# A change to a kernel

A Trainium2 kernel in raw Bass. Each change is traced through the code before it is run; then its result is given, and at the end why.

## The inputs

From the reference program:

~~~python
kernel_name = 'mk_adj_resnorm_d2_adj_512_573718'
_drawn_inputs = setup_inputs
def setup_inputs(seed: int = 0):
    np.random.seed(seed)
    _w = jnp.asarray
    def _rec_inputs():
        import jax
        import jax.numpy as jnp
        _gk = jax.random.key(seed)
        x = -0.000929 + 1 * jax.random.normal(jax.random.fold_in(_gk, 1), (64, 256, 512), jnp.float32)
        _a = jax.random.bernoulli(jax.random.fold_in(_gk, 2), 0.125, (256, 256))
        adj = _a.astype(jnp.int32)
        return x, adj
    x, adj = _rec_inputs()
    def _L0_gnn_setup():
        import jax, jax.numpy as jnp
        import numpy as np
        B, K, DIN, DOUT = (32, 64, 512, 512)
        key = jax.random.key(seed)
        k1, k2, k3, k4 = jax.random.split(key, 4)
        x = jax.random.normal(k1, (B, K, DIN), dtype=jnp.float32)
        adj = jax.random.randint(k2, (K, K), 0, 2, dtype=jnp.int32)
        W = jax.random.normal(k3, (DOUT, 2 * DIN), dtype=jnp.float32) * 0.02
        b = jax.random.normal(k4, (DOUT,), dtype=jnp.float32) * 0.02
        return {'x': x, 'adj': adj, 'W': W, 'b': b}
    _L0_gnn_all = _L0_gnn_setup()
    _L0_gnn_in = {k: v for k, v in _L0_gnn_all.items() if k in ('W', 'b', )}
    del _L0_gnn_all
    def _L1_gnn_setup():
        import jax, jax.numpy as jnp
        import numpy as np
        D_MODEL = 512
        NUM_HEADS = 8
        D_HEAD = D_MODEL // NUM_HEADS
        B, N = (4, 2048)
        key = jax.random.key(seed)
        ks = jax.random.split(key, 10)
        s = 1.0 / np.sqrt(D_MODEL)
        inp = {'h': jax.random.normal(ks[0], (B, N, D_MODEL), dtype=jnp.float32), 'adj': jax.random.randint(ks[1], (N, N), 0, 2, dtype=jnp.int32), 'Wq': jax.random.uniform(ks[2], (D_MODEL, D_MODEL), jnp.float32, -s, s), 'bq': jax.random.uniform(ks[3], (D_MODEL,), jnp.float32, -s, s), 'Wk': jax.random.uniform(ks[4], (D_MODEL, D_MODEL), jnp.float32, -s, s), 'bk': jax.random.uniform(ks[5], (D_MODEL,), jnp.float32, -s, s), 'Wv': jax.random.uniform(ks[6], (D_MODEL, D_MODEL), jnp.float32, -s, s), 'bv': jax.random.uniform(ks[7], (D_MODEL,), jnp.float32, -s, s), 'Wo': jax.random.uniform(ks[8], (D_MODEL, D_MODEL), jnp.float32, -s, s), 'bo': jax.random.uniform(ks[9], (D_MODEL,), jnp.float32, -s, s)}
        return inp
    _L1_gnn_all = _L1_gnn_setup()
    _L1_gnn_in = {k: v for k, v in _L1_gnn_all.items() if k in ('Wq', 'bq', 'Wk', 'bk', 'Wv', 'bv', 'Wo', 'bo', )}
    del _L1_gnn_all
    return {
        "x": x,
        "adj": adj,
        "L0_gnn_W": _L0_gnn_in["W"],
        "L0_gnn_b": _L0_gnn_in["b"],
        "L1_gnn_Wq": _L1_gnn_in["Wq"],
        "L1_gnn_bq": _L1_gnn_in["bq"],
        "L1_gnn_Wk": _L1_gnn_in["Wk"],
        "L1_gnn_bk": _L1_gnn_in["bk"],
        "L1_gnn_Wv": _L1_gnn_in["Wv"],
        "L1_gnn_bv": _L1_gnn_in["bv"],
        "L1_gnn_Wo": _L1_gnn_in["Wo"],
        "L1_gnn_bo": _L1_gnn_in["bo"],
    }
def setup_inputs(seed=0):
    import zlib
    import numpy as np
    out = dict(_drawn_inputs(seed))
    spreads = {}
    factors = {'L1_gnn_Wq': 2.745,
     'L1_gnn_bq': 8.0,
     'L1_gnn_Wk': 2.742,
     'L1_gnn_bk': 8.0,
     'L1_gnn_bv': 3.887}
    for name, (base, spread) in spreads.items():
        noise = np.random.default_rng([zlib.crc32(name.encode()), seed]).standard_normal(out[name].shape)
        drawn = base * np.exp(spread * noise) if base else spread * noise
        out[name] = jnp.asarray(drawn.astype(out[name].dtype))
    for name, factor in factors.items():
        out[name] = (out[name] * factor).astype(out[name].dtype)
    return out
~~~

## The kernel

This version passes the check below. Parts that the changes do not touch are left out, as marked.

~~~python
from contextlib import ExitStack
import concourse.bass as bass
from concourse import mybir
F32 = mybir.dt.float32
F32R = mybir.dt.float32r
I32 = mybir.dt.int32
ALU = mybir.AluOpType
ACT = mybir.ActivationFunctionType
AX_X = mybir.AxisListType.X
P = 128
HEADS = 8
EPS = 1e-5
MASKED = -3.0e38
MAX_FLOOR = -1.0e37
WEIGHTS = ("wj", "wi", "wq", "wk", "wv", "wo")
def build(nc, x, xT, adj, adjT, w0T, b0, wqT, wkT, wvT, woT, bq, bk, bv, bo, out):
    B, N, D = x.shape
    DH = D // HEADS
    R = N // P
    C = D // P
    G = HEADS // 2
    HALF = P // 2
    SCALE = float(DH) ** -0.5
# ... lines 24 to 30 left out
    with ExitStack() as ctx:
        def sb(name, shape, dt=F32):
            return ctx.enter_context(nc.sbuf_tensor(name, shape, dt))
        def sem(name):
            return ctx.enter_context(nc.semaphore(name))
        def bank(name):
            return ctx.enter_context(nc.psum_tensor(name, [P, 512], F32))
# ... lines 38 to 48 left out
        bq_cols = sb("bq_cols", [P, C])
        bk_cols = sb("bk_cols", [P, C])
# ... lines 51 to 58 left out
        hb = sb("hb", [P, 2, R, D])
        hT_hi = sb("hT_hi", [P, C, N], F32R)
        hT_lo = sb("hT_lo", [P, C, N], F32R)
        q_both = sb("q_both", [P, HEADS, N], F32R)
        k_twice = sb("k_twice", [P, HEADS, N], F32R)
        k_lo = sb("k_lo", [P, C, N], F32R)
        v_both = sb("v_both", [P, R, HEADS, 2 * DH], F32R)
        probs = sb("probs", [P, 2, 2, R, N])
        pT_hi = sb("pT_hi", [P, 2, R, N], F32R)
        pT_lo = sb("pT_lo", [P, 2, R, N], F32R)
# ... lines 69 to 85 left out
        adj_f = h[:, 0, :]
        b0_rows = h[:, 1, :]
        proj = [bank(f"proj{i}") for i in range(3)]
        score = [bank(f"score{i}") for i in range(2)]
        pt = [bank(f"pt{i}") for i in range(2)]
        av = bank("av")
        BANK = {"mj": (0, 1), "mi": (2, 0), "agg": (1, 2), "y": (0, 1), "hT": (2, 0),
                "q": (1, 2), "k": (0, 1), "v": (2, 1)}
# ... lines 94 to 96 left out
        zeroed, ident_ready = sem("zeroed"), sem("ident_ready")
        adj_ready, deg_ready, deg_b0_ready = sem("adj_ready"), sem("deg_ready"), sem("deg_b0_ready")
        xT_loaded, x_loaded, out_stored = sem("xT_loaded"), sem("x_loaded"), sem("out_stored")
        k_copied = [sem("k_copied0"), sem("k_copied1")]
        norm_odd_done = sem("norm_odd_done")
        xT_hi_done, xT_split = sem("xT_hi_done"), sem("xT_split")
        xb_ready, hb_ready, o_split = sem("xb_ready"), sem("hb_ready"), sem("o_split")
        done = {k: sem(f"{k}_done") for k in BANK}
        score_done, pt_done, av_done = sem("score_done"), sem("pt_done"), sem("av_done")
        hi = {k: sem(f"{k}_hi_done") for k in ("mj", "hT", "q", "k", "v")}
        exp_done, norm_even_done, pt_hi_done = sem("exp_done"), sem("norm_even_done"), sem("pt_hi_done")
        o_part_done, o_hi_done = sem("o_part_done"), sem("o_hi_done")
        read = {k: sem(f"{k}_read") for k in BANK}
        max_done, bias_done, inv_done = sem("max_done"), sem("bias_done"), sem("inv_done")
        pt_read, av_read = sem("pt_read"), sem("av_read")
# ... lines 112 to 126 left out
        def _(sp):
            def load_xT(n):
                sp.dma_start(xT_raw[:, :, :], xT_cols[n, :, :, :]).then_inc(xT_loaded, 16)
            def load_x(n):
                sp.dma_start(xb[:, :, :], x_rows[n, :, :, :]).then_inc(x_loaded, 16)
            def store(b, parity):
                sp.wait_ge(normed["out"], R * (b + 1))
                sp.dma_start(out_rows[b, :, :, :], hb[:, parity, :, :]).then_inc(out_stored, 16)
            def copy_k(n, half):
                sp.wait_ge(hi["k"], 2 * n + half + 1)
                for i in range(2):
                    heads = slice(4 * half + i, 4 * half + i + 3, 2)
                    sp.dma_start(k_twice[(1 - i) * HALF:(2 - i) * HALF, heads, :].bitcast(F32),
                                 k_twice[i * HALF:(i + 1) * HALF, heads, :].bitcast(F32)).then_inc(k_copied[half], 16)
            def step(b, parity, y_=True, ahead=True):
                if ahead:
                    sp.wait_ge(xT_split, b + 2)
                    load_xT(b + 2)
                sp.wait_ge(read["mi"], R * (b + 1))
                load_x(b + 1)
                copy_k(b + 1, 0)
                copy_k(b + 1, 1)
                if y_:
                    store(b - 1, 1 - parity)
            def load_weight(i):
                if i >= 2:
                    sp.wait_ge(w_split, i - 1)
                sp.dma_start(stage_of(i), w_dram[WEIGHTS[i]].rearrange("(c p) o -> p c o",
                                                                       p=P)).then_inc(w_loaded[WEIGHTS[i]], 16)
# ... lines 156 to 170 left out
            sp.dma_start(bq_cols[:, :], bq).then_inc(bias_loaded, 16)
            sp.dma_start(bk_cols[:, :], bk).then_inc(bias_loaded, 16)
            sp.dma_start(bv_cols[:, :], bv).then_inc(bias_loaded, 16)
            load_weight(4)
            load_weight(5)
            copy_k(0, 0)
            copy_k(0, 1)
            steps(sp, step, lambda b: store(b - 1, 0))
            store(B - 1, (B - 1) % 2)
            sp.wait_ge(out_stored, 16 * B)
        @block.gpsimd
        def _(pool):
# ... lines 183 to 189 left out
            def normalise_odd(b, g):
                pool.wait_ge(inv_done, G * b + g + 1)
                pool.tensor_tensor(probs[:, g % 2, 1, :, :], probs[:, g % 2, 1, :, :],
                                   row_inv[:, g % 2, R:2 * R].unsqueeze(2).to_broadcast([P, R, N]),
                                   ALU.mult).then_inc(norm_odd_done, 1)
# ... lines 195 to 201 left out
            def residual(n, parity, stored):
                pool.wait_ge(normed["h"], R * (n + 1))
                if stored:
                    pool.wait_ge(out_stored, 16 * (n - 1))
                for r in range(R):
                    last = pool.tensor_tensor(hb[:, parity, r, :], h[:, r, :], bo_rows[:, :], ALU.add)
                last.then_inc(hb_ready, 1)
            def root(which, n):
                pool.wait_ge(aggr_done[which], R * n + R)
                pool.tensor_tensor(var_eps[which][:, :], mean_var[which][:, :, 1], eps_cols[:, :],
                                   ALU.add).then_inc(var_eps_done[which], 1)
                pool.wait_ge(var_eps_done[which], n + 1)
                pool.tensor_tensor(rstd[which][:, :], var_eps[which][:, :], power_cols[:, :],
                                   ALU.pow).then_inc(rstd_done[which], 1)
            def split_o(b, g):
                pool.wait_ge(o_hi_done, G * b + g + 1)
                pool.tensor_tensor(oT_lo[:, g, :], oT[:, :], oT_hi[:, g, :].bitcast(F32),
                                   ALU.subtract).then_inc(o_split, 1)
# ... lines 220 to 237 left out
            def step(b, parity, y_=True, ahead=True):
                n = b + 1
                add_bias(n)
                normalise_odd(b, 0)
                root("h", n)
                normalise_odd(b, 1)
                normalise_odd(b, 2)
                if ahead: xT_high(b + 2)
                if ahead: split_xT(b + 2)
                split_o(b, 0)
                normalise_odd(b, 3)
                if y_: root("out", b - 1)
                split_o(b, 1)
                split_o(b, 2)
                residual(n, 1 - parity, stored=y_)
                split_o(b, 3)
            def last_step(b):
                normalise_odd(b, 0)
                normalise_odd(b, 1)
                normalise_odd(b, 2)
                split_o(b, 0)
                normalise_odd(b, 3)
                root("out", b - 1)
                split_o(b, 1)
                split_o(b, 2)
                split_o(b, 3)
            steps(pool, step, last_step)
            root("out", B - 1)
        @block.tensor
        def _(pe):
# ... lines 268 to 288 left out
            def mi(n, r, first=False):
                if first and r == 0:
                    pe.wait_ge(w_split, 2)
                if r == 1:
                    pe.wait_ge(read["mj"], R * n + 1)
                rows_times_w("mi", r, xT_hi, xT_lo, "wi")
# ... lines 295 to 352 left out
            def k(n, half, first=False):
                if first:
                    pe.wait_ge(w_split, 4)
                if half == 1:
                    pe.wait_ge(read["q"], 2 * n + 1)
                cols_of("k", n, half, "wk")
# ... lines 359 to 363 left out
                else:
                    pe.wait_ge(read["k"], 2 * n + 2)
                rows_times_w("v", r, hT_hi, hT_lo, "wv")
            def scores(b, g, first=False):
                pe.wait_ge(read["q"], 2 * b + g // 2 + 1)
                pe.wait_ge(read["k"], 2 * b + g // 2 + 1)
                pe.wait_ge(k_copied[g // 2], 32 * (b + 1))
                if not (first and g == 0):
                    pe.wait_ge(max_done, 2 * (G * b + g))
                blocks = [(i, r) for i in range(2) for r in range(R)]
                for i, r in blocks:
                    head = 2 * g + i
                    pe.matmul(score[i][:, r * N:(r + 1) * N], q_both[:, head, r * P:(r + 1) * P],
                              k_twice[:, head, :], start=(r == 0), stop=False, skip_group_check=True)
                for i, r in [(i, r) for r in range(R) for i in range(2)]:
                    head, home = 2 * g + i, slice(i * HALF, (i + 1) * HALF)
                    last = pe.matmul(score[i][:, r * N:(r + 1) * N], q_both[home, head, r * P:(r + 1) * P],
                                     k_lo[home, g, :], start=False, stop=True, skip_group_check=True)
                    if r == R - 1:
                        last.then_inc(score_done, 1)
            def transpose_p(b, g, i, first=False):
                pe.wait_ge((norm_even_done, norm_odd_done)[i], G * b + g + 1)
                if not (first and g == 0):
                    pe.wait_ge(pt_read, 2 * (G * b + g) + i - 1)
                dst = pt[i][:, :].rearrange("p (k q) -> p k q", k=R)
                for kt in range(R):
                    for r in range(R):
                        last = pe.transpose(dst[:, kt, r * P:(r + 1) * P],
# ... lines 392 to 405 left out
            def step(b, parity, y_=True, ahead=True):
                n = b + 1
                mj(n, 0)
                scores(b, 0, not y_)
                mj(n, 1)
                mi(n, 0)
                scores(b, 1)
                mi(n, 1)
                aggregate(n, 0)
                aggregate(n, 1)
                transpose_p(b, 0, 0, not y_)
                transpose_p(b, 0, 1, not y_)
                scores(b, 2)
                if y_: y(b - 1, 0)
                if y_: y(b - 1, 1)
                transpose_h(n, 0)
                transpose_h(n, 1)
                scores(b, 3)
                transpose_p(b, 1, 0)
                transpose_p(b, 1, 1)
                attend(b, 0, not y_)
                q(n, 0)
                q(n, 1)
                transpose_p(b, 2, 0)
                transpose_p(b, 2, 1)
                attend(b, 1)
                k(n, 0)
                k(n, 1)
                transpose_p(b, 3, 0)
                attend(b, 2)
                transpose_p(b, 3, 1)
                v(n, 0)
                v(n, 1)
                attend(b, 3)
            for r in range(R):
                mj(0, r, first=True)
            for r in range(R):
# ... lines 443 to 452 left out
            for r in range(R):
                v(0, r, first=True)
            pe.wait_ge(w_split, len(WEIGHTS))
            def last_step(b):
                scores(b, 0)
                scores(b, 1)
                transpose_p(b, 0, 0)
                transpose_p(b, 0, 1)
                scores(b, 2)
                y(b - 1, 0, tail=True)
                scores(b, 3)
                transpose_p(b, 1, 0)
                transpose_p(b, 1, 1)
                attend(b, 0)
                y(b - 1, 1, tail=True)
                transpose_p(b, 2, 0)
                attend(b, 1)
                transpose_p(b, 2, 1)
                attend(b, 2)
                transpose_p(b, 3, 0)
# ... lines 473 to 477 left out
        def _(act):
# ... lines 479 to 481 left out
            def mj_high(n, r):
                copy_hi("mj", n, r, mj_hi[:, r, :], proj[BANK["mj"][r]][:, :])
            def hT_high(n, half):
                copy_hi("hT", n, half, hT_hi[:, 2 * half:2 * half + 2, :],
                        proj[BANK["hT"][half]][:, :].rearrange("p (c n) -> p c n", c=2))
            def v_high(n, r):
                if r == 0 and not (type(n) is int and n == 0):
                    act.wait_ge(av_done, G * n)
                copy_hi("v", n, r, v_both[:, r, :, 0:DH],
                        proj[BANK["v"][r]][:, :].rearrange("p (h d) -> p h d", h=HEADS))
            def heads_used(n, half):
                if not (type(n) is int and n == 0):
                    act.wait_ge(score_done, 2 * G * (n - 1) + G * (half + 1))
            def q_high(n, half):
                heads_used(n, half)
                act.wait_ge(done["q"], 2 * n + half + 1)
                for c in range(2):
                    t = 2 * half + c
                    src = proj[BANK["q"][half]][:, c * N:(c + 1) * N]
                    for i in range(2):
                        home = slice(i * HALF, (i + 1) * HALF)
                        last = nc.scalar.activation(q_both[home, 2 * t + i, :], src[home, :], ACT.Identity,
                                                    bias=bq_cols[home, t:t + 1])
                last.then_inc(hi["q"], 1)
            def k_high(n, half):
                heads_used(n, half)
                act.wait_ge(done["k"], 2 * n + half + 1)
                for c in range(2):
                    t = 2 * half + c
                    src = proj[BANK["k"][half]][:, c * N:(c + 1) * N]
                    for i in range(2):
                        home = slice(i * HALF, (i + 1) * HALF)
                        last = nc.scalar.activation(k_twice[home, 2 * t + i, :], src[home, :], ACT.Identity,
                                                    bias=bk_cols[home, t:t + 1])
                last.then_inc(hi["k"], 1)
            def exponentials(b, g):
                act.wait_ge(bias_done, G * b + g + 1)
                for i in range(2):
                    for r in range(R):
# ... lines 521 to 525 left out
            def normalise_even(b, g):
                act.wait_ge(inv_done, G * b + g + 1)
                for r in range(R):
                    e = probs[:, g % 2, 0, r, :]
                    last = nc.scalar.activation(e, e, ACT.Copy, scale=row_inv[:, g % 2, r:r + 1])
                last.then_inc(norm_even_done, 1)
            def pt_high(b, g, i, first=False):
                act.wait_ge(pt_done, 2 * (G * b + g) + i + 1)
                if i == 0 and not (first and g == 0):
                    act.wait_ge(av_done, G * b + g)
                nc.scalar.copy(pT_hi[:, i, :, :],
                               pt[i][:, :].rearrange("p (k q) -> p k q", k=R)).then_inc(pt_hi_done, 1)
            def o_low_part(b, g, first=False):
                act.wait_ge(av_done, G * b + g + 1)
                if not (first and g == 0):
                    act.wait_ge(av_read, G * b + g)
                nc.scalar.copy(o_part[:, :, :],
                               av[HALF:P, :].rearrange("p (i n) -> p i n", i=2)).then_inc(o_part_done, 1)
            def o_high(b, g, first=False):
                act.wait_ge(av_read, G * b + g + 1)
                if g == 0 and not first:
                    act.wait_ge(done["y"], R * b)
                nc.scalar.copy(oT_hi[:, g, :], oT[:, :]).then_inc(o_hi_done, 1)
            def step(b, parity, y_=True, ahead=True):
                n = b + 1
                mj_high(n, 0)
                exponentials(b, 0)
                mj_high(n, 1)
                normalise_even(b, 0)
                exponentials(b, 1)
                pt_high(b, 0, 0, not y_)
                normalise_even(b, 1)
                pt_high(b, 0, 1, not y_)
                exponentials(b, 2)
                hT_high(n, 0)
                hT_high(n, 1)
                normalise_even(b, 2)
                pt_high(b, 1, 0)
                pt_high(b, 1, 1)
                o_low_part(b, 0, not y_)
                exponentials(b, 3)
                q_high(n, 0)
                q_high(n, 1)
                o_high(b, 0, not y_)
                o_low_part(b, 1)
                pt_high(b, 2, 0)
                pt_high(b, 2, 1)
                normalise_even(b, 3)
                k_high(n, 0)
                k_high(n, 1)
                o_high(b, 1)
                pt_high(b, 3, 0)
                pt_high(b, 3, 1)
                o_low_part(b, 2)
                v_high(n, 0)
                v_high(n, 1)
                o_high(b, 2)
                o_low_part(b, 3)
                o_high(b, 3)
            def split_weight(i):
                act.wait_ge(w_loaded[WEIGHTS[i]], 16)
                nc.scalar.copy(w_hi[WEIGHTS[i]][:, :, :], stage_of(i)).then_inc(w_hi_done, 1)
            split_weight(0)
# ... lines 589 to 603 left out
            def last_step(b):
# ... lines 605 to 607 left out
                pt_high(b, 0, 0)
                pt_high(b, 0, 1)
                normalise_even(b, 1)
                exponentials(b, 2)
                normalise_even(b, 2)
                pt_high(b, 1, 0)
                pt_high(b, 1, 1)
                o_low_part(b, 0)
                exponentials(b, 3)
                o_high(b, 0)
                o_low_part(b, 1)
                pt_high(b, 2, 0)
                pt_high(b, 2, 1)
                o_high(b, 1)
                normalise_even(b, 3)
                o_low_part(b, 2)
                pt_high(b, 3, 0)
# ... lines 625 to 630 left out
        def _(dve):
            V = nc.vector
# ... lines 633 to 635 left out
            def mj_low(n, r):
                low("mj", n, r, mj_lo[:, r, :], proj[BANK["mj"][r]][:, :], mj_hi[:, r, :])
            def hT_low(n, half):
                cs = slice(2 * half, 2 * half + 2)
                low("hT", n, half, hT_lo[:, cs, :],
                    proj[BANK["hT"][half]][:, :].rearrange("p (c n) -> p c n", c=2), hT_hi[:, cs, :])
            def v_low(n, r):
                low("v", n, r, v_both[:, r, :, DH:2 * DH],
                    proj[BANK["v"][r]][:, :].rearrange("p (h d) -> p h d", h=HEADS), v_both[:, r, :, 0:DH])
            def biased_low(kind, n, half, bias, high, dst):
                dve.wait_ge(hi[kind], 2 * n + half + 1)
                for c in range(2):
                    t = 2 * half + c
                    src = proj[BANK[kind][half]][:, c * N:(c + 1) * N]
                    for i in range(2):
                        home = slice(i * HALF, (i + 1) * HALF)
                        last = V.scalar_tensor_tensor(
                            out=dst(t, i), in0=src[home, :], scalar=bias[home, t:t + 1],
                            in1=high[home, 2 * t + i, :].bitcast(F32), op0=ALU.add, op1=ALU.subtract)
                last.then_inc(read[kind], 1)
            def q_low(n, half):
                biased_low("q", n, half, bq_cols, q_both,
                           lambda t, i: q_both[(1 - i) * HALF:(2 - i) * HALF, 2 * t + i, :])
            def k_low_half(n, half):
                biased_low("k", n, half, bk_cols, k_twice,
                           lambda t, i: k_lo[i * HALF:(i + 1) * HALF, t, :])
            def maxima(b, g, first=False):
                for i in range(2):
                    dve.wait_ge(score_done, 2 * (G * b + g) + i + 1)
                    if i == 0 and not (first and g < 2):
                        dve.wait_ge(pt_done, 2 * (G * b + g) - 2)
                    dve.nop(nofuse=True)
                    for r in range(R):
                        s = R * i + r
                        last = V.tensor_tensor_reduce(
                            out=probs[:, g % 2, i, r, :], in0=score[i][:, r * N:(r + 1) * N],
                            in1=mask_add[:, r, :], scale=1.0, scalar=MASKED, op0=ALU.add, op1=ALU.max,
                            accum_out=row_max[:, g % 2, s:s + 1])
                    last.then_inc(max_done, 1)
                dve.wait_ge(max_done, 2 * (G * b + g) + 2)
                V.tensor_scalar(exp_bias[:, g % 2, :], row_max[:, g % 2, :], MAX_FLOOR, -SCALE,
                                ALU.max, ALU.mult).then_inc(bias_done, 1)
            def inverse_sums(b, g):
                dve.wait_ge(exp_done, G * b + g + 1)
                V.reciprocal(row_inv[:, g % 2, :], row_sum[:, g % 2, :]).then_inc(inv_done, 1)
            def pt_low(b, g, i):
                dve.wait_ge(pt_hi_done, 2 * (G * b + g) + i + 1)
                V.tensor_tensor(pT_lo[:, i, :, :], pt[i][:, :].rearrange("p (k q) -> p k q", k=R),
                                pT_hi[:, i, :, :].bitcast(F32), ALU.subtract).then_inc(pt_read, 1)
            def o_sum(b, g, first=False):
                dve.wait_ge(o_part_done, G * b + g + 1)
                if not (first and g == 0):
# ... lines 688 to 701 left out
            def agg_sum(n, r):
                dve.wait_ge(done["agg"], R * n + r + 1)
                dve.wait_ge(read["mi"], R * n + r + 1)
                V.tensor_tensor(h[:, r, :], proj[BANK["agg"][r]][:, :], h[:, r, :],
                                ALU.add).then_inc(read["agg"], 1)
            def y_sum(b, r, parity):
                dve.wait_ge(done["y"], R * b + r + 1)
                dve.wait_ge(hb_ready, b + 1)
                V.tensor_tensor(hb[:, parity, r, :], proj[BANK["y"][r]][:, :], hb[:, parity, r, :],
                                ALU.add).then_inc(read["y"], 1)
            h_row = lambda r: h[:, r, :]
            hb_row = [lambda r: hb[:, 0, r, :], lambda r: hb[:, 1, r, :]]
            def norm_stats(which, n, r, summed, row):
                dve.wait_ge(summed, R * n + r + 1)
                V.bn_stats(stats[which][:, r, :], row(r)).then_inc(stats_done[which], 1)
            def norm_mean(which, n):
                dve.wait_ge(stats_done[which], R * n + R)
                dve.nop(nofuse=True)
                for r in range(R):
                    V.bn_aggr(mean_var[which][:, r, :], stats[which][:, r, :]).then_inc(aggr_done[which], 1)
            def norm_apply(which, n, row):
                dve.wait_ge(rstd_done[which], n + 1)
                for r in range(R):
                    V.tensor_scalar(row(r), row(r), mean_var[which][:, r, 0:1], rstd[which][:, r:r + 1],
                                    ALU.subtract, ALU.mult).then_inc(normed[which], 1)
            def step(b, parity, y_=True, ahead=True):
                n, other = b + 1, 1 - parity
                maxima(b, 0, not y_)
                mj_low(n, 0)
                mi_sum(n, 0)
                mj_low(n, 1)
                inverse_sums(b, 0)
                maxima(b, 1, not y_)
                mi_sum(n, 1)
                agg_sum(n, 0)
                agg_sum(n, 1)
                norm_stats("h", n, 0, read["agg"], h_row)
                norm_stats("h", n, 1, read["agg"], h_row)
                inverse_sums(b, 1)
                norm_mean("h", n)
                maxima(b, 2)
                norm_apply("h", n, h_row)
                if y_: y_sum(b - 1, 0, other)
                pt_low(b, 0, 0)
                pt_low(b, 0, 1)
                if y_: y_sum(b - 1, 1, other)
                inverse_sums(b, 2)
                hT_low(n, 0)
                hT_low(n, 1)
                maxima(b, 3)
                if y_: norm_stats("out", b - 1, 0, read["y"], hb_row[other])
                pt_low(b, 1, 0)
                pt_low(b, 1, 1)
                o_sum(b, 0, not y_)
                inverse_sums(b, 3)
                if y_: norm_stats("out", b - 1, 1, read["y"], hb_row[other])
                q_low(n, 0)
                q_low(n, 1)
                o_sum(b, 1)
                pt_low(b, 2, 0)
                pt_low(b, 2, 1)
                if y_: norm_mean("out", b - 1)
                k_low_half(n, 0)
                k_low_half(n, 1)
                pt_low(b, 3, 0)
                o_sum(b, 2)
                pt_low(b, 3, 1)
                if y_: norm_apply("out", b - 1, hb_row[other])
                v_low(n, 0)
                v_low(n, 1)
                o_sum(b, 3)
            def split_weight(i):
                dve.wait_ge(w_hi_done, i + 1)
                V.tensor_tensor(w_lo[WEIGHTS[i]][:, :, :], stage_of(i), w_hi[WEIGHTS[i]][:, :, :].bitcast(F32),
                                ALU.subtract).then_inc(w_split, 1)
            split_weight(0)
            split_weight(1)
# ... lines 779 to 811 left out
            def last_step(b):
                maxima(b, 0)
                inverse_sums(b, 0)
                maxima(b, 1)
                inverse_sums(b, 1)
                maxima(b, 2)
                pt_low(b, 0, 0)
                pt_low(b, 0, 1)
                y_sum(b - 1, 0, 0)
                inverse_sums(b, 2)
                maxima(b, 3)
                pt_low(b, 1, 0)
                pt_low(b, 1, 1)
                o_sum(b, 0)
                norm_stats("out", b - 1, 0, read["y"], hb_row[0])
                y_sum(b - 1, 1, 0)
                inverse_sums(b, 3)
                norm_stats("out", b - 1, 1, read["y"], hb_row[0])
                norm_mean("out", b - 1)
                o_sum(b, 1)
                pt_low(b, 2, 0)
                pt_low(b, 2, 1)
                norm_apply("out", b - 1, hb_row[0])
                o_sum(b, 2)
                pt_low(b, 3, 0)
                pt_low(b, 3, 1)
                o_sum(b, 3)
            steps(dve, step, last_step)
            for r in range(R):
                y_sum(B - 1, r, 1)
# ... lines 842 to 844 left out
def kernel(**inputs):
# ... lines 846 to 863 left out
    for name, a in laid_out.items():
        a = np.ascontiguousarray(a)
        arrays[f"in_{name}"] = a
        args.append(nc.dram_tensor(f"in_{name}", a.shape, mybir.dt.from_np(a.dtype), kind="ExternalInput").ap())
    args.append(nc.dram_tensor("out_0", x.shape, F32, kind="ExternalOutput").ap())
# ... lines 869 to 872 left out
~~~

## The check

Each version is built for the chip and then run in the instruction-level simulator with its race detector on. The run must end, and the outputs must be finite and agree with the reference within bounds. A version can fail by a data race, a semaphore race, a deadlock, NaN or inf, wrong values, a read of memory that it has not written, or a refusal by the build. The simulator fills memory that was never written with NaN and refuses most reads of bytes that still belong to an earlier tile.

## Change 1, to the kernel above

~~~diff
--- before.py
+++ after.py
@@ -59,8 +59,9 @@
         hb = sb("hb", [P, 2, R, D])
         hT_hi = sb("hT_hi", [P, C, N], F32R)
         hT_lo = sb("hT_lo", [P, C, N], F32R)
-        q_both = sb("q_both", [P, HEADS, N], F32R)
-        k_twice = sb("k_twice", [P, HEADS, N], F32R)
+        q_hi = sb("q_hi", [P, C, N], F32R)
+        q_lo = sb("q_lo", [P, C, N], F32R)
+        k_hi = sb("k_hi", [P, C, N], F32R)
         k_lo = sb("k_lo", [P, C, N], F32R)
         v_both = sb("v_both", [P, R, HEADS, 2 * DH], F32R)
         probs = sb("probs", [P, 2, 2, R, N])
@@ -86,8 +87,7 @@
         adj_f = h[:, 0, :]
         b0_rows = h[:, 1, :]
         proj = [bank(f"proj{i}") for i in range(3)]
-        score = [bank(f"score{i}") for i in range(2)]
-        pt = [bank(f"pt{i}") for i in range(2)]
+        attn = [bank(f"attn{i}") for i in range(4)]
         av = bank("av")
         BANK = {"mj": (0, 1), "mi": (2, 0), "agg": (1, 2), "y": (0, 1), "hT": (2, 0),
                 "q": (1, 2), "k": (0, 1), "v": (2, 1)}
@@ -97,7 +97,6 @@
         zeroed, ident_ready = sem("zeroed"), sem("ident_ready")
         adj_ready, deg_ready, deg_b0_ready = sem("adj_ready"), sem("deg_ready"), sem("deg_b0_ready")
         xT_loaded, x_loaded, out_stored = sem("xT_loaded"), sem("x_loaded"), sem("out_stored")
-        k_copied = [sem("k_copied0"), sem("k_copied1")]
         norm_odd_done = sem("norm_odd_done")
         xT_hi_done, xT_split = sem("xT_hi_done"), sem("xT_split")
         xb_ready, hb_ready, o_split = sem("xb_ready"), sem("hb_ready"), sem("o_split")
@@ -132,20 +131,12 @@
             def store(b, parity):
                 sp.wait_ge(normed["out"], R * (b + 1))
                 sp.dma_start(out_rows[b, :, :, :], hb[:, parity, :, :]).then_inc(out_stored, 16)
-            def copy_k(n, half):
-                sp.wait_ge(hi["k"], 2 * n + half + 1)
-                for i in range(2):
-                    heads = slice(4 * half + i, 4 * half + i + 3, 2)
-                    sp.dma_start(k_twice[(1 - i) * HALF:(2 - i) * HALF, heads, :].bitcast(F32),
-                                 k_twice[i * HALF:(i + 1) * HALF, heads, :].bitcast(F32)).then_inc(k_copied[half], 16)
             def step(b, parity, y_=True, ahead=True):
                 if ahead:
                     sp.wait_ge(xT_split, b + 2)
                     load_xT(b + 2)
                 sp.wait_ge(read["mi"], R * (b + 1))
                 load_x(b + 1)
-                copy_k(b + 1, 0)
-                copy_k(b + 1, 1)
                 if y_:
                     store(b - 1, 1 - parity)
             def load_weight(i):
@@ -173,8 +164,6 @@
             sp.dma_start(bv_cols[:, :], bv).then_inc(bias_loaded, 16)
             load_weight(4)
             load_weight(5)
-            copy_k(0, 0)
-            copy_k(0, 1)
             steps(sp, step, lambda b: store(b - 1, 0))
             store(B - 1, (B - 1) % 2)
             sp.wait_ge(out_stored, 16 * B)
@@ -239,27 +228,27 @@
                 n = b + 1
                 add_bias(n)
                 normalise_odd(b, 0)
+                normalise_odd(b, 1)
                 root("h", n)
-                normalise_odd(b, 1)
-                normalise_odd(b, 2)
                 if ahead: xT_high(b + 2)
                 if ahead: split_xT(b + 2)
                 split_o(b, 0)
+                split_o(b, 1)
+                normalise_odd(b, 2)
                 normalise_odd(b, 3)
                 if y_: root("out", b - 1)
-                split_o(b, 1)
                 split_o(b, 2)
                 residual(n, 1 - parity, stored=y_)
                 split_o(b, 3)
             def last_step(b):
                 normalise_odd(b, 0)
                 normalise_odd(b, 1)
+                split_o(b, 0)
+                split_o(b, 1)
                 normalise_odd(b, 2)
-                split_o(b, 0)
                 normalise_odd(b, 3)
+                split_o(b, 2)
                 root("out", b - 1)
-                split_o(b, 1)
-                split_o(b, 2)
                 split_o(b, 3)
             steps(pool, step, last_step)
             root("out", B - 1)
@@ -364,28 +353,26 @@
                 else:
                     pe.wait_ge(read["k"], 2 * n + 2)
                 rows_times_w("v", r, hT_hi, hT_lo, "wv")
-            def scores(b, g, first=False):
-                pe.wait_ge(read["q"], 2 * b + g // 2 + 1)
-                pe.wait_ge(read["k"], 2 * b + g // 2 + 1)
-                pe.wait_ge(k_copied[g // 2], 32 * (b + 1))
-                if not (first and g == 0):
-                    pe.wait_ge(max_done, 2 * (G * b + g))
-                blocks = [(i, r) for i in range(2) for r in range(R)]
-                for i, r in blocks:
-                    head = 2 * g + i
-                    pe.matmul(score[i][:, r * N:(r + 1) * N], q_both[:, head, r * P:(r + 1) * P],
-                              k_twice[:, head, :], start=(r == 0), stop=False, skip_group_check=True)
-                for i, r in [(i, r) for r in range(R) for i in range(2)]:
-                    head, home = 2 * g + i, slice(i * HALF, (i + 1) * HALF)
-                    last = pe.matmul(score[i][:, r * N:(r + 1) * N], q_both[home, head, r * P:(r + 1) * P],
-                                     k_lo[home, g, :], start=False, stop=True, skip_group_check=True)
-                    if r == R - 1:
-                        last.then_inc(score_done, 1)
-            def transpose_p(b, g, i, first=False):
+            def scores(b, pair, first=False):
+                pe.wait_ge(read["q"], 2 * b + pair + 1)
+                pe.wait_ge(read["k"], 2 * b + pair + 1)
+                if not (first and pair == 0):
+                    pe.wait_ge(pt_read, 2 * (G * b + 2 * pair))
+                for g in (2 * pair, 2 * pair + 1):
+                    terms = [(q_hi, k_hi), (q_lo, k_hi), (q_hi, k_lo)]
+                    for r in range(R):
+                        for j, (q_, k_) in enumerate(terms):
+                            for i in range(2):
+                                home = slice(i * HALF, (i + 1) * HALF)
+                                last = pe.matmul(attn[2 * (g % 2) + i][:, r * N:(r + 1) * N],
+                                                 q_[home, g, r * P:(r + 1) * P], k_[home, g, :],
+                                                 start=(r == 0 and j == 0), stop=(j == len(terms) - 1),
+                                                 skip_group_check=True)
+                                if r == R - 1 and j == len(terms) - 1:
+                                    last.then_inc(score_done, 1)
+            def transpose_p(b, g, i):
                 pe.wait_ge((norm_even_done, norm_odd_done)[i], G * b + g + 1)
-                if not (first and g == 0):
-                    pe.wait_ge(pt_read, 2 * (G * b + g) + i - 1)
-                dst = pt[i][:, :].rearrange("p (k q) -> p k q", k=R)
+                dst = attn[2 * (g % 2) + i][:, :].rearrange("p (k q) -> p k q", k=R)
                 for kt in range(R):
                     for r in range(R):
                         last = pe.transpose(dst[:, kt, r * P:(r + 1) * P],
@@ -409,34 +396,32 @@
                 scores(b, 0, not y_)
                 mj(n, 1)
                 mi(n, 0)
-                scores(b, 1)
                 mi(n, 1)
+                transpose_p(b, 0, 0)
+                transpose_p(b, 0, 1)
                 aggregate(n, 0)
                 aggregate(n, 1)
-                transpose_p(b, 0, 0, not y_)
-                transpose_p(b, 0, 1, not y_)
-                scores(b, 2)
+                attend(b, 0, not y_)
+                transpose_p(b, 1, 0)
+                transpose_p(b, 1, 1)
                 if y_: y(b - 1, 0)
+                attend(b, 1)
+                scores(b, 1)
                 if y_: y(b - 1, 1)
                 transpose_h(n, 0)
                 transpose_h(n, 1)
-                scores(b, 3)
-                transpose_p(b, 1, 0)
-                transpose_p(b, 1, 1)
-                attend(b, 0, not y_)
                 q(n, 0)
                 q(n, 1)
                 transpose_p(b, 2, 0)
                 transpose_p(b, 2, 1)
-                attend(b, 1)
                 k(n, 0)
+                attend(b, 2)
+                transpose_p(b, 3, 0)
+                transpose_p(b, 3, 1)
                 k(n, 1)
-                transpose_p(b, 3, 0)
-                attend(b, 2)
-                transpose_p(b, 3, 1)
+                attend(b, 3)
                 v(n, 0)
                 v(n, 1)
-                attend(b, 3)
             for r in range(R):
                 mj(0, r, first=True)
             for r in range(R):
@@ -455,18 +440,16 @@
             pe.wait_ge(w_split, len(WEIGHTS))
             def last_step(b):
                 scores(b, 0)
-                scores(b, 1)
+                y(b - 1, 0, tail=True)
                 transpose_p(b, 0, 0)
                 transpose_p(b, 0, 1)
-                scores(b, 2)
-                y(b - 1, 0, tail=True)
-                scores(b, 3)
+                attend(b, 0)
                 transpose_p(b, 1, 0)
                 transpose_p(b, 1, 1)
-                attend(b, 0)
                 y(b - 1, 1, tail=True)
+                scores(b, 1)
+                attend(b, 1)
                 transpose_p(b, 2, 0)
-                attend(b, 1)
                 transpose_p(b, 2, 1)
                 attend(b, 2)
                 transpose_p(b, 3, 0)
@@ -492,28 +475,18 @@
             def heads_used(n, half):
                 if not (type(n) is int and n == 0):
                     act.wait_ge(score_done, 2 * G * (n - 1) + G * (half + 1))
-            def q_high(n, half):
+            def biased_high(kind, n, half, bias, dst):
                 heads_used(n, half)
-                act.wait_ge(done["q"], 2 * n + half + 1)
+                act.wait_ge(done[kind], 2 * n + half + 1)
                 for c in range(2):
                     t = 2 * half + c
-                    src = proj[BANK["q"][half]][:, c * N:(c + 1) * N]
-                    for i in range(2):
-                        home = slice(i * HALF, (i + 1) * HALF)
-                        last = nc.scalar.activation(q_both[home, 2 * t + i, :], src[home, :], ACT.Identity,
-                                                    bias=bq_cols[home, t:t + 1])
-                last.then_inc(hi["q"], 1)
+                    last = nc.scalar.activation(dst[:, t, :], proj[BANK[kind][half]][:, c * N:(c + 1) * N],
+                                                ACT.Identity, bias=bias[:, t:t + 1])
+                last.then_inc(hi[kind], 1)
+            def q_high(n, half):
+                biased_high("q", n, half, bq_cols, q_hi)
             def k_high(n, half):
-                heads_used(n, half)
-                act.wait_ge(done["k"], 2 * n + half + 1)
-                for c in range(2):
-                    t = 2 * half + c
-                    src = proj[BANK["k"][half]][:, c * N:(c + 1) * N]
-                    for i in range(2):
-                        home = slice(i * HALF, (i + 1) * HALF)
-                        last = nc.scalar.activation(k_twice[home, 2 * t + i, :], src[home, :], ACT.Identity,
-                                                    bias=bk_cols[home, t:t + 1])
-                last.then_inc(hi["k"], 1)
+                biased_high("k", n, half, bk_cols, k_hi)
             def exponentials(b, g):
                 act.wait_ge(bias_done, G * b + g + 1)
                 for i in range(2):
@@ -534,7 +507,8 @@
                 if i == 0 and not (first and g == 0):
                     act.wait_ge(av_done, G * b + g)
                 nc.scalar.copy(pT_hi[:, i, :, :],
-                               pt[i][:, :].rearrange("p (k q) -> p k q", k=R)).then_inc(pt_hi_done, 1)
+                               attn[2 * (g % 2) + i][:, :].rearrange("p (k q) -> p k q",
+                                                                     k=R)).then_inc(pt_hi_done, 1)
             def o_low_part(b, g, first=False):
                 act.wait_ge(av_done, G * b + g + 1)
                 if not (first and g == 0):
@@ -551,37 +525,37 @@
                 mj_high(n, 0)
                 exponentials(b, 0)
                 mj_high(n, 1)
+                exponentials(b, 1)
                 normalise_even(b, 0)
-                exponentials(b, 1)
+                normalise_even(b, 1)
                 pt_high(b, 0, 0, not y_)
-                normalise_even(b, 1)
                 pt_high(b, 0, 1, not y_)
+                o_low_part(b, 0, not y_)
+                pt_high(b, 1, 0)
+                pt_high(b, 1, 1)
+                o_high(b, 0, not y_)
+                o_low_part(b, 1)
                 exponentials(b, 2)
+                o_high(b, 1)
                 hT_high(n, 0)
                 hT_high(n, 1)
+                exponentials(b, 3)
                 normalise_even(b, 2)
-                pt_high(b, 1, 0)
-                pt_high(b, 1, 1)
-                o_low_part(b, 0, not y_)
-                exponentials(b, 3)
                 q_high(n, 0)
+                normalise_even(b, 3)
                 q_high(n, 1)
-                o_high(b, 0, not y_)
-                o_low_part(b, 1)
                 pt_high(b, 2, 0)
                 pt_high(b, 2, 1)
-                normalise_even(b, 3)
                 k_high(n, 0)
-                k_high(n, 1)
-                o_high(b, 1)
+                o_low_part(b, 2)
                 pt_high(b, 3, 0)
                 pt_high(b, 3, 1)
-                o_low_part(b, 2)
+                o_high(b, 2)
+                k_high(n, 1)
+                o_low_part(b, 3)
+                o_high(b, 3)
                 v_high(n, 0)
                 v_high(n, 1)
-                o_high(b, 2)
-                o_low_part(b, 3)
-                o_high(b, 3)
             def split_weight(i):
                 act.wait_ge(w_loaded[WEIGHTS[i]], 16)
                 nc.scalar.copy(w_hi[WEIGHTS[i]][:, :, :], stage_of(i)).then_inc(w_hi_done, 1)
@@ -608,17 +582,17 @@
                 pt_high(b, 0, 0)
                 pt_high(b, 0, 1)
                 normalise_even(b, 1)
-                exponentials(b, 2)
-                normalise_even(b, 2)
+                o_low_part(b, 0)
                 pt_high(b, 1, 0)
                 pt_high(b, 1, 1)
-                o_low_part(b, 0)
+                o_high(b, 0)
+                exponentials(b, 2)
+                o_low_part(b, 1)
+                normalise_even(b, 2)
                 exponentials(b, 3)
-                o_high(b, 0)
-                o_low_part(b, 1)
+                o_high(b, 1)
                 pt_high(b, 2, 0)
                 pt_high(b, 2, 1)
-                o_high(b, 1)
                 normalise_even(b, 3)
                 o_low_part(b, 2)
                 pt_high(b, 3, 0)
@@ -646,19 +620,14 @@
                 dve.wait_ge(hi[kind], 2 * n + half + 1)
                 for c in range(2):
                     t = 2 * half + c
-                    src = proj[BANK[kind][half]][:, c * N:(c + 1) * N]
-                    for i in range(2):
-                        home = slice(i * HALF, (i + 1) * HALF)
-                        last = V.scalar_tensor_tensor(
-                            out=dst(t, i), in0=src[home, :], scalar=bias[home, t:t + 1],
-                            in1=high[home, 2 * t + i, :].bitcast(F32), op0=ALU.add, op1=ALU.subtract)
+                    last = V.scalar_tensor_tensor(
+                        out=dst[:, t, :], in0=proj[BANK[kind][half]][:, c * N:(c + 1) * N], scalar=bias[:, t:t + 1],
+                        in1=high[:, t, :].bitcast(F32), op0=ALU.add, op1=ALU.subtract)
                 last.then_inc(read[kind], 1)
             def q_low(n, half):
-                biased_low("q", n, half, bq_cols, q_both,
-                           lambda t, i: q_both[(1 - i) * HALF:(2 - i) * HALF, 2 * t + i, :])
+                biased_low("q", n, half, bq_cols, q_hi, q_lo)
             def k_low_half(n, half):
-                biased_low("k", n, half, bk_cols, k_twice,
-                           lambda t, i: k_lo[i * HALF:(i + 1) * HALF, t, :])
+                biased_low("k", n, half, bk_cols, k_hi, k_lo)
             def maxima(b, g, first=False):
                 for i in range(2):
                     dve.wait_ge(score_done, 2 * (G * b + g) + i + 1)
@@ -668,7 +637,7 @@
                     for r in range(R):
                         s = R * i + r
                         last = V.tensor_tensor_reduce(
-                            out=probs[:, g % 2, i, r, :], in0=score[i][:, r * N:(r + 1) * N],
+                            out=probs[:, g % 2, i, r, :], in0=attn[2 * (g % 2) + i][:, r * N:(r + 1) * N],
                             in1=mask_add[:, r, :], scale=1.0, scalar=MASKED, op0=ALU.add, op1=ALU.max,
                             accum_out=row_max[:, g % 2, s:s + 1])
                     last.then_inc(max_done, 1)
@@ -680,7 +649,8 @@
                 V.reciprocal(row_inv[:, g % 2, :], row_sum[:, g % 2, :]).then_inc(inv_done, 1)
             def pt_low(b, g, i):
                 dve.wait_ge(pt_hi_done, 2 * (G * b + g) + i + 1)
-                V.tensor_tensor(pT_lo[:, i, :, :], pt[i][:, :].rearrange("p (k q) -> p k q", k=R),
+                V.tensor_tensor(pT_lo[:, i, :, :],
+                                attn[2 * (g % 2) + i][:, :].rearrange("p (k q) -> p k q", k=R),
                                 pT_hi[:, i, :, :].bitcast(F32), ALU.subtract).then_inc(pt_read, 1)
             def o_sum(b, g, first=False):
                 dve.wait_ge(o_part_done, G * b + g + 1)
@@ -726,50 +696,50 @@
                                     ALU.subtract, ALU.mult).then_inc(normed[which], 1)
             def step(b, parity, y_=True, ahead=True):
                 n, other = b + 1, 1 - parity
+                mj_low(n, 0)
                 maxima(b, 0, not y_)
-                mj_low(n, 0)
-                mi_sum(n, 0)
+                maxima(b, 1, not y_)
                 mj_low(n, 1)
                 inverse_sums(b, 0)
-                maxima(b, 1, not y_)
+                mi_sum(n, 0)
+                inverse_sums(b, 1)
                 mi_sum(n, 1)
+                pt_low(b, 0, 0)
+                pt_low(b, 0, 1)
                 agg_sum(n, 0)
                 agg_sum(n, 1)
                 norm_stats("h", n, 0, read["agg"], h_row)
                 norm_stats("h", n, 1, read["agg"], h_row)
-                inverse_sums(b, 1)
                 norm_mean("h", n)
-                maxima(b, 2)
+                o_sum(b, 0, not y_)
+                pt_low(b, 1, 0)
+                pt_low(b, 1, 1)
                 norm_apply("h", n, h_row)
                 if y_: y_sum(b - 1, 0, other)
-                pt_low(b, 0, 0)
-                pt_low(b, 0, 1)
+                o_sum(b, 1)
+                maxima(b, 2)
+                if y_: norm_stats("out", b - 1, 0, read["y"], hb_row[other])
+                maxima(b, 3)
                 if y_: y_sum(b - 1, 1, other)
-                inverse_sums(b, 2)
                 hT_low(n, 0)
                 hT_low(n, 1)
-                maxima(b, 3)
-                if y_: norm_stats("out", b - 1, 0, read["y"], hb_row[other])
-                pt_low(b, 1, 0)
-                pt_low(b, 1, 1)
-                o_sum(b, 0, not y_)
+                inverse_sums(b, 2)
+                if y_: norm_stats("out", b - 1, 1, read["y"], hb_row[other])
+                if y_: norm_mean("out", b - 1)
                 inverse_sums(b, 3)
-                if y_: norm_stats("out", b - 1, 1, read["y"], hb_row[other])
                 q_low(n, 0)
+                if y_: norm_apply("out", b - 1, hb_row[other])
                 q_low(n, 1)
-                o_sum(b, 1)
                 pt_low(b, 2, 0)
                 pt_low(b, 2, 1)
-                if y_: norm_mean("out", b - 1)
                 k_low_half(n, 0)
+                o_sum(b, 2)
+                pt_low(b, 3, 0)
+                pt_low(b, 3, 1)
                 k_low_half(n, 1)
-                pt_low(b, 3, 0)
-                o_sum(b, 2)
-                pt_low(b, 3, 1)
-                if y_: norm_apply("out", b - 1, hb_row[other])
+                o_sum(b, 3)
                 v_low(n, 0)
                 v_low(n, 1)
-                o_sum(b, 3)
             def split_weight(i):
                 dve.wait_ge(w_hi_done, i + 1)
                 V.tensor_tensor(w_lo[WEIGHTS[i]][:, :, :], stage_of(i), w_hi[WEIGHTS[i]][:, :, :].bitcast(F32),
@@ -813,28 +783,28 @@
                 maxima(b, 0)
                 inverse_sums(b, 0)
                 maxima(b, 1)
+                y_sum(b - 1, 0, 0)
                 inverse_sums(b, 1)
-                maxima(b, 2)
                 pt_low(b, 0, 0)
                 pt_low(b, 0, 1)
-                y_sum(b - 1, 0, 0)
+                norm_stats("out", b - 1, 0, read["y"], hb_row[0])
+                o_sum(b, 0)
+                pt_low(b, 1, 0)
+                pt_low(b, 1, 1)
+                maxima(b, 2)
                 inverse_sums(b, 2)
                 maxima(b, 3)
-                pt_low(b, 1, 0)
-                pt_low(b, 1, 1)
-                o_sum(b, 0)
-                norm_stats("out", b - 1, 0, read["y"], hb_row[0])
-                y_sum(b - 1, 1, 0)
+                o_sum(b, 1)
                 inverse_sums(b, 3)
-                norm_stats("out", b - 1, 1, read["y"], hb_row[0])
-                norm_mean("out", b - 1)
-                o_sum(b, 1)
                 pt_low(b, 2, 0)
                 pt_low(b, 2, 1)
-                norm_apply("out", b - 1, hb_row[0])
+                y_sum(b - 1, 1, 0)
+                norm_stats("out", b - 1, 1, read["y"], hb_row[0])
                 o_sum(b, 2)
+                norm_mean("out", b - 1)
                 pt_low(b, 3, 0)
                 pt_low(b, 3, 1)
+                norm_apply("out", b - 1, hb_row[0])
                 o_sum(b, 3)
             steps(dve, step, last_step)
             for r in range(R):
~~~

### Trace

1. The diff, in order.
   - Buffers: `q_both`/`k_twice` (8 KiB per partition each) become `q_hi`, `q_lo`, `k_hi` (4 KiB each).
   - PSUM: `score[2]` and `pt[2]` become `attn[4]`, indexed `2*(g%2)+i`.
   - SP: `copy_k` and `k_copied` go.
   - Pool: `normalise_odd`, `root` and `split_o` are reordered in both steps.
   - PE: `scores` now takes a pair of groups, and `transpose_p` loses its `pt_read` wait. Both steps are reordered.
   - ACT: `biased_high` is full width, `pt_high` reads `attn`, both steps are reordered.
   - DVE: `biased_low`, `maxima` and `pt_low` use the new names, both steps are reordered.

2. Space. SBUF falls by 4 KiB per partition. PSUM is 3 `proj` + 4 `attn` + 1 `av` = 8 banks, as before. No printed line still uses an old name; the omitted lines cannot be checked for one.

3. Values. Does the new product equal the old? Chunk `t` holds head `2t` in partitions 0-63 and head `2t+1` in 64-127. `q_[home, g, ...]` with `home` by `i` is therefore head `2g+i`. The old form stacked hi and lo in one contraction of 128, then added `q_hi·k_lo`. The new terms are `(q_hi, k_hi), (q_lo, k_hi), (q_hi, k_lo)`, which is the same sum. The bias slice `bias[:, t:t + 1]` covers both halves.

4. Written bits. Per bank, `start=(r == 0 and j == 0)` clears the bits of the whole bank. Row block r=0 fills columns 0-255 over three matmuls. Block r=1 begins without start on columns 256-511, whose bits are clear, so it overwrites and then adds twice. The PSUM page of the Trainium skill states this rule. The next `scores` start on that bank comes in a later pair.

5. Row tiles. The K=64 operands at partitions 0 and 64 run as different row tiles, and the PSUM page warns against two row tiles writing one bank together. Here i=0 writes only banks 0 and 2, and i=1 only 1 and 3. The two concurrent tiles never share a bank.

6. Operands. The activation reads PSUM and writes 128 partitions of SBUF. `scalar_tensor_tensor` has one PSUM tensor (`in0`) and one SBUF tensor (`in1`), all starting at partition 0. Both are legal.

7. Can transposes overwrite scores that DVE still reads? `transpose_p(b, g, i)` waits for `norm_even_done` or `norm_odd_done` at 4b+g+1. Each follows `inv_done`, then `exp_done`, then `bias_done`, which follows `dve.wait_ge(max_done, 2 * (G * b + g) + 2)`. Both heads' reads of `attn` are complete by then. The body of `exponentials` is partly omitted; the chain uses its printed `bias_done` wait and `exp_done`, which `inverse_sums` awaits.

8. Can scores overwrite transposes still being read? Pair 0 of b waits `pt_read` 8b, so all eight `pt_low` of b-1 are done. Pair 1 waits 8b+4, so groups 0 and 1 are done. `pt_low` waits on `pt_hi_done`, so the ACT read is done too. At b=0 pair 0 needs none; pair 1 waits 4. Groups 2 and 3 transpose into banks already cleared by that wait, so the `pt_read` wait removed from `transpose_p` is covered.

9. Score reads. PE finishes in order, and the last i=0 and i=1 matmuls of each group increment `score_done`. `maxima(b,1)` awaits 8b+3 and 8b+4. While PE writes banks 2 and 3, DVE reads 0 and 1.

10. Operand lifetimes. `q_high(n, 0)` waits `score_done` 8(n-1)+4: exactly pair 0, which reads chunks 0 and 1. Half 1 waits 8n. `q_lo` and `k_lo` are written after `hi[kind]`, which inherits that wait. PE's waits on `read["q"]` and `read["k"]` at 2b+pair+1 follow the hi writes through DVE, so losing `k_copied` opens nothing: no DMA now writes K.

11. Probability slots. `maxima(b,2)` waits `pt_done` 8b+2, so group 0's transposes are done; `maxima(b,1)` waits 8b. `row_inv`, `row_sum` and `exp_bias` slots follow the same chain, since their readers precede those transposes. `pt_high(b,g,0)` still waits `av_done` 4b+g before replacing `pT_hi`.

12. SP. `load_x` keeps `read["mi"]`, `load_xT` keeps `xT_split`, and stores keep `normed["out"]`. `residual` awaits 16(n-1); the next store needs a root that Pool issues after that residual, so increments of two stores do not mix.

13. Deadlock in a middle step, first half. `scores(b,0)` feeds both maxima, exponentials and inverses; DVE's `mi_sum(n,1)` needs `mi(n,1)`, ahead of the transposes in PE. Then come `pt_low(b,0,*)`, `attend(b,0)`, `o_low_part(b,0)` and `o_sum(b,0)`. ACT's `o_high(b,0)` waits `done["y"]` R·b, and `y(b-1,1)` now stands after `attend(b,1)` and `scores(b,1)`. Is that a circle? `pt_high(b,1,*)` precedes `o_high(b,0)` on ACT, and `pt_low(b,1,*)` precedes `o_sum(b,1)` on DVE. PE can thus pass `attend(b,1)`, `scores(b,1)` (pt_read 8b+4) and y without `o_high(b,0)`. The order is open.

14. Second half. `o_low_part(b,1)` then feeds `o_sum(b,1)`, given Pool's `split_o(b,0)`. `maxima(b,2)` releases `exponentials(b,2)`, then `o_high(b,1)`, the hT copies and `exponentials(b,3)`. `inverse_sums(b,2)` and `(b,3)` feed the normalisations, Pool reaching its own after `split_o(b,1)`. `root("out", b-1)` follows `normalise_odd(b,3)`, and its `norm_mean` precedes `inverse_sums(b,3)`. Then q, transposes 2, `k(n,0)`, attend 2, transposes 3, `k(n,1)`, attend 3 and v meet matching ACT and DVE orders. On PE and ACT, `proj` use keeps its old order. Unseen waits in `attend`, `o_sum` and `aggregate` cannot be quoted.

15. Last step. `o_high(b,0)` needs `y(b-1,1)`, issued before `scores(b,1)`. `exponentials(b,2)` needs `maxima(b,2)`, after `pt_low(b,1,1)`. `o_low_part(b,1)` needs attend 1, just after `scores(b,1)`. `norm_apply` awaits the root after `split_o(b,2)`, whose `o_high(b,2)` needs only `o_sum(b,2)`, earlier on DVE. Some ACT and PE tail lines are left out; the printed order shows no circle.

16. Weighing. No race, bad value or cycle remains in the printed code. The riskiest new access is PE writing scores into banks holding transposes; `pe.wait_ge(pt_read, 2 * (G * b + 2 * pair))` closes it, and the norm waits close the reverse. The remaining risk is the hidden tail. The forecast is a pass.

Verdict before the run: it passes the check (chance of passing: 87 in 100).

### Result

The version passed the check. It also gave the right result on a Trainium2 chip.

## Why change 1 passed

A near version deadlocked:

~~~text
DeadlockException: Deadlock detected!
simulate(): machine quiescent with 51 timeline(s) still parked — deadlock:
  core 0 I-1272: parked on SemWait { wait: SyncWait { sync_type: semaphore, id: 118, ant_name: Some("norm_odd_done"), wait_mode: sem_ge_reg, wait_value: None, wait_reg: Some("PE_tmp_1264") }, receive_overhead_ns: 29 }
  core 0 I-1289: 
~~~

From that version to this one:

~~~diff
--- before.py
+++ after.py
@@ -235,9 +235,9 @@
                 split_o(b, 0)
                 split_o(b, 1)
-                residual(n, 1 - parity, stored=y_)
                 normalise_odd(b, 2)
                 normalise_odd(b, 3)
                 if y_: root("out", b - 1)
                 split_o(b, 2)
+                residual(n, 1 - parity, stored=y_)
                 split_o(b, 3)
             def last_step(b):
~~~

The new order could most easily have broken on Pool, in `step`. `residual(n, 1 - parity, stored=y_)` waits `out_stored` at `16 * (n - 1)`. With n = b+1 that is 16b, so the store of batch b-1 must have finished before its half of `hb` is refilled.

That store waits `normed["out"]` at R·b. The count comes from DVE's `norm_apply("out", b - 1, ...)`, which waits `rstd_done`, raised by Pool's own `root("out", b - 1)`. Pool's queue is in order, so `if y_: root("out", b - 1)` has to stand before `residual`. Here it does.

The near version put `residual` before `normalise_odd(b, 2)`, `normalise_odd(b, 3)` and that root. From b = 1, the first step with `y_`, Pool would wait for a store that needs a root behind it. The message shows a PE instruction parked on `norm_odd_done`, likely `transpose_p(b, 2, 1)`, whose `normalise_odd(b, 2)` was stuck behind `residual`.

The rule comes from the code's waits and in-order queues; the message confirms the stall. PSUM reuse is closed separately by `pe.wait_ge(pt_read, 2 * (G * b + 2 * pair))`.

The trace in hindsight. The forecast was right. Steps 13 to 15, the order walk, decided it, but they never tested `residual` against the root its store needs. Step 12 came nearest, "the next store needs a root that Pool issues after that residual", which concerns the store after the awaited one. Step 14 placed the root after `normalise_odd(b, 3)` without linking it to `residual`. Step 16 ranked bank reuse as riskiest; the near run exposed Pool's order instead. Steps 14 and 15 rested partly on left-out lines of `attend`, `o_sum`, `aggregate` and the tails of the last step. The pass settles the deadlock doubt for this order, hidden tail included, and the chip run also gave the right result.

To carry over. When a change reorders calls on one in-order engine queue, follow each wait through the other engines back to its source; if the chain ends on the same queue, that source must be issued before the wait.
